# A change to a kernel

A Trainium2 kernel in raw Bass. Each change is traced through the code before it is run; then its result is given, and at the end why.

## The inputs

The reference program's inputs, by name, type and shape:

~~~text
x: float32 [32, 128, 128]
ctx_1024: float32 [32, 128, 128]
mask_BxS2_fk1: float32 [32, 128]
L0_xattn_Wq: float32 [128, 128]
L0_xattn_bq: float32 [128]
L0_xattn_Wk: float32 [128, 128]
L0_xattn_bk: float32 [128]
L0_xattn_Wv: float32 [128, 128]
L0_xattn_bv: float32 [128]
L0_xattn_Wo: float32 [128, 128]
L0_xattn_bo: float32 [128]
L0_ffn_gate_w: float32 [32, 128]
L0_ffn_w1: float32 [32, 128, 96]
L0_ffn_w3: float32 [32, 128, 96]
L0_ffn_w2: float32 [32, 96, 128]
L0_ffn_e_bias: float32 [32]
L1_xattn_Wq: float32 [128, 1024]
L1_xattn_Wk: float32 [128, 1024]
L1_xattn_Wv: float32 [128, 1024]
L1_xattn_Wo: float32 [1024, 128]
L1_ffn_gate_w: float32 [128, 8]
L1_ffn_w1: float32 [8, 128, 64]
L1_ffn_w3: float32 [8, 128, 64]
L1_ffn_w2: float32 [8, 64, 128]
L1_ffn_ws1: float32 [128, 128]
L1_ffn_ws3: float32 [128, 128]
L1_ffn_ws2: float32 [128, 128]
~~~

## The kernel

This version passes the check below. Parts that the changes do not touch are left out, as marked.

~~~python
import concourse.bass as bass
from concourse import mybir
from contextlib import ExitStack
import math
import numpy as np
F32 = mybir.dt.float32
F32R = mybir.dt.float32r
F16 = mybir.dt.float16
I32 = mybir.dt.int32
U32 = mybir.dt.uint32
ACT = mybir.ActivationFunctionType
ALU = mybir.AluOpType
AX = mybir.AxisListType
B, S, D = 32, 128, 128
P = 128
H = 16
D0, D1 = D // H, 64
GB = 4
G = B // GB
EPS = 1e-5
E0, I0, K0 = 32, 96, 4
E1, I1, K1, HS = 8, 64, 2, 128
# ... lines 23 to 25 left out
NONE = -1e30
# ... lines 27 to 34 left out
    g, at = divmod(s + FILL0, 8)
# ... lines 36 to 42 left out
def attention0(nc, mem, psum, x_all, ctx_all, const, w, dram, ctx_rows):
    NP = 2 * B
    FIRST, LAST = -FILL0, NP + 5
    scale = float(np.float32(1.0) / np.sqrt(np.float32(D0)))
    lifted = LN_LIFT / scale
    def sb(name, shape, dt=F32):
        return mem.enter_context(nc.sbuf_tensor(f"{name}_a0", shape, dt))
    def sem(name):
        return mem.enter_context(nc.semaphore(f"{name}_a0"))
    ident = const["ident"]
# ... lines 53 to 64 left out
    rden, att, att_t = sb("rden", [P, H]), sb("att", [P, D]), sb("att_t", [P, D])
# ... lines 66 to 75 left out
    s_rden, s_att, s_att_mm, s_att_t, s_out, s_x = (sem(n) for n in ("rden", "att", "att_mm", "att_t", "out", "x"))
# ... lines 77 to 417 left out
    for kind, lag in (("y", 13), ("l", 14), ("m", 17)):
# ... lines 419 to 421 left out
def places1(first, last):
    place, n = {}, 0
# ... lines 424 to 428 left out
    return place
def grading(nc, mem):
    def sb(name, shape, dt=F32):
        return mem.enter_context(nc.sbuf_tensor(f"{name}_c1", shape, dt))
    tiles = {"xhat2": sb("xhat2", [P, GB, D]), "stats2": sb("stats2", [P, GB, 6]), "meanvar2": sb("meanvar2", [P, GB, 2]),
# ... lines 434 to 443 stand in the diff
    scale = float(np.float32(1.0) / np.sqrt(np.float32(HD)))
    place = places1(FIRST, LAST)
    def sb(name, shape, dt=F32):
        return mem.enter_context(nc.sbuf_tensor(f"{name}_a1", shape, dt))
    def sem(name):
        return mem.enter_context(nc.semaphore(f"{name}_a1"))
    ident, sel, mask = const["ident"], w["sel"], const["mask"]
# ... lines 451 to 462 left out
    att, att_t = sb("att", [P, 2, 512]), sb("att_t", [P, 1024])
    T_BANK, M_BANK, PV = psum[:, 0:2, :], psum[:, 2:4, :], psum[:, 4:6, 0:4 * (HD + 1)]
    SHARED = [psum[:, 6 + n, :] for n in range(RING1)]
    s_set, s_stats, s_mv, s_var, s_rstd, s_xhat = (sem(n) for n in ("set", "stats", "mv", "var", "rstd", "xhat"))
    s_keys, s_vals = [sem(f"keys{n}") for n in range(2)], [sem(f"vals{n}") for n in range(2)]
    s_full, s_upper, s_free = ([sem(f"{n}{i}") for i in range(RING1)] for n in ("full", "upper", "free"))
    s_mm, s_max, s_sc, s_exp, s_pv = (sem(n) for n in ("max_mm", "max", "scores", "exp", "pv"))
    s_den, s_rden, s_att = sem("den"), sem("rden"), sem("att")
    s_fetch, s_add, s_whole = [sem(f"fetch{n}") for n in range(NF1)], sem("add"), sem("whole")
# ... lines 472 to 478 stand in the diff
        b, half = n
        return q[:, b // GB % 2, 4 * half:4 * half + 4, b % GB * P:(b % GB + 1) * P]
# ... lines 481 to 487 stand in the diff
                    sp.wait_ge(s_sc, 8 * (g - 2) + 8)
                for n in range(2):
                    for part, k_half in enumerate((k_a, k_b)):
                        sp.dma_start(k_half[:, g % 2, 4 * n:4 * n + 4, :], keys[g, n, :, part]).then_inc(s_keys[g % 2], 16)
                if g >= 2:
# ... lines 493 to 498 stand in the diff
                bank, n = place[item]
                pe.wait_ge(s_free[bank], n + 1)
            def scores(s):
                b, j = divmod(s, 2)
                tok, par = slice(b % GB * P, (b % GB + 1) * P), b // GB % 2
                await_free(("nmt", b))
                if s:
                    pe.wait_ge(s_exp, s)
                for i in range(4):
                    ch = 4 * j + i
                    for hi_q, hi_k in ((True, True), (False, True), (True, False)):
                        for part in range(2):
                            rows = slice(64 * part, 64 * part + 64)
# ... lines 512 to 514 left out
                    for part in range(2):
                        rows = slice(64 * part, 64 * part + 64)
# ... lines 517 to 519 left out
            def maxima(s):
# ... lines 521 to 527 left out
                for i in range(4):
                    for part in range(2):
                        rows = slice(64 * part, 64 * part + 64)
# ... lines 531 to 547 left out
            def shared(item):
                kind, n = item
                bank, count = place[item]
# ... lines 551 to 556 left out
                elif kind == "q":
                    await_free(("x", n[0]))
                    w_hi, w_lo = w["wq"]
                    for i in range(4):
                        cols, part = slice((4 * n[1] + i) * P, (4 * n[1] + i + 1) * P), o[:, i * P:(i + 1) * P]
# ... lines 562 to 568 left out
                elif kind == "l":
                    await_free(("y", n))
                    for t in range(GB):
                        tok = slice((n * GB + t) * P, (n * GB + t + 1) * P)
                        scored = o[:, t * E1:(t + 1) * E1]
                        nc.tensor.matmul(scored, y[0][:, tok], gate[0][:, :], start=True, stop=False)
                        nc.tensor.matmul(scored, y[0][:, tok], gate[1][:, :], start=False, stop=False)
                        last_ = nc.tensor.matmul(scored, y[1][:, tok], gate[0][:, :], start=False, stop=True)
# ... lines 577 to 584 stand in the diff
                elif kind == "att":
                    b, j = divmod(n, 2)
                    pe.wait_ge(s_att, n + 1)
                    for m in range(4):
                        last_ = nc.tensor.transpose(o[:, m * P:(m + 1) * P],
                                                    att[:, j, m * P:(m + 1) * P], ident[:])
                else:
                    await_free(("att", 2 * n))
                    await_free(("att", 2 * n + 1))
# ... lines 594 to 610 left out
        def _(act):
            def exponentials(s):
# ... lines 613 to 616 left out
                nc.scalar.activation(probs[:, s % 3, :], pair, ACT.Exp, scale=scale).then_inc(s_exp, 1)
            def shared(item):
                kind, n = item
                bank, count = place[item]
# ... lines 621 to 623 left out
                act.wait_ge(s_full[bank], count + 1)
                if kind == "x":
                    nc.scalar.activation(x_hi[:, :], o[:, 0:P], ACT.Copy).then_inc(s_upper[bank], 1)
                elif kind == "q":
                    if n[0] >= 2 * GB:
                        act.wait_ge(s_sc, 2 * (n[0] - 2 * GB) + 2)
                    nc.scalar.activation(queries(q_a, n), o.rearrange("p (c k) -> p c k", k=P), ACT.Copy).then_inc(s_upper[bank], 1)
                elif kind == "y":
                    nc.scalar.activation(y[0][:, n * 512:(n + 1) * 512], o, ACT.Copy).then_inc(s_upper[bank], 1)
                elif kind == "l":
                    if n:
                        act.wait_ge(s_comb, n)
                    nc.scalar.activation(expo[:, :, :], o[:, 0:GB * E1].rearrange("p (t e) -> p t e", e=E1), ACT.Exp,
# ... lines 637 to 646 stand in the diff
                    nc.scalar.activation(negmax_t[:, n % 2, :], o[:, 0:P], ACT.Copy).then_inc(s_free[bank], 1)
                else:
                    b, j = divmod(n, 2)
                    if j == 0 and b:
                        out_bank, out_n = place[("out", b - 1)]
                        act.wait_ge(s_full[out_bank], out_n + 1)
                    nc.scalar.activation(att_t[:, 512 * j:512 * j + 512], o, ACT.Copy).then_inc(s_free[bank], 1)
# ... lines 654 to 661 left out
        def _(dve):
# ... lines 663 to 668 left out
                    last_ = nc.vector.scalar_tensor_tensor(x_b, fetched[:, b % NF1, k, :], chosen["share"][:, b, k:k + 1], x_b,
                                                           ALU.mult, ALU.add)
                    last_.then_inc(s_add if k < K0 - 1 else s_whole, 1)
            def statistics(b):
                dve.wait_ge(s_whole, b + 1)
                nc.vector.bn_stats(stats[:, :], x_all[:, b * D:(b + 1) * D]).then_inc(s_stats, 1)
                dve.wait_ge(s_stats, b + 1)
                if b >= 2:
                    dve.wait_ge(s_xhat, b - 1)
                nc.vector.bn_aggr(meanvar[:, b % 2, :], stats[:, :]).then_inc(s_mv, 1)
            def shared(item):
# ... lines 680 to 686 stand in the diff
                    x_b = x_all[:, n * D:(n + 1) * D]
# ... lines 688 to 694 stand in the diff
                elif kind == "q":
                    last_ = nc.vector.tensor_tensor(queries(q_b, n), o.rearrange("p (c k) -> p c k", k=P), queries(q_a, n),
                                                    ALU.subtract)
# ... lines 698 to 705 stand in the diff
                dve.wait_ge(s_mm, s + 1)
                if j == 0 and b >= 2:
                    bank, n = place[("nmt", b - 2)]
# ... lines 709 to 712 left out
            def attention_out(s):
# ... lines 714 to 723 left out
                dst = att[:, j, :].rearrange("p (i n d) -> p n i d", n=2, d=HD)
# ... lines 725 to 727 left out
            def after(instruction):
                done[0] += 1
                instruction.then_inc(s_choice, 1)
                dve.wait_ge(s_choice, done[0])
# ... lines 732 to 743 left out
            def grade(g):
                bank, n = place[("l", g)]
                dve.wait_ge(s_free[bank], n + 1)
# ... lines 747 to 756 left out
            def share(g):
                after(nc.vector.scalar_tensor_tensor(earned[:, :, :], marked[:, :, 0:E1], 1.5 * NONE, biased[:, :, 0:E1],
                                                     ALU.is_lt, ALU.mult))
                after(nc.vector.tensor_reduce(total[:, :], earned[:, :, :], AX.X, ALU.add))
                after(nc.vector.reciprocal(total[:, :], total[:, :]))
# ... lines 762 to 779 stand in the diff
                    shared(item)
                if 0 <= s - 1 < NP:
                    attention_out(s - 1)
# ... lines 783 to 854 left out
                nc.tensor.transpose(bank[n][:, 0:rows], raw[name], const["ident"][0:rows, 0:rows]).then_inc(s_mm, 1)
# ... lines 856 to 878 left out
def experts0(nc, mem, psum, x_all, ctx_all, const, w, a, dram, chosen, later, kept, last):
    rows_x, rows_y = dram
    keys, vals = kept
    ident = const["ident"]
    def sb(name, shape, dt=F32):
        return mem.enter_context(nc.sbuf_tensor(f"{name}_x0", shape, dt))
    def sem(name):
        return mem.enter_context(nc.semaphore(f"{name}_x0"))
# ... lines 887 to 895 left out
    with ExitStack() as routing:
        def rt(name, shape, dt=F32):
            return routing.enter_context(nc.sbuf_tensor(f"{name}_r0", shape, dt))
        def rsem(name):
            return routing.enter_context(nc.semaphore(f"{name}_r0"))
# ... lines 901 to 906 left out
        half = rt("half", [P, 192], F16)
        ABOVE, UP_TO, BELOW = half[:, 0:128], half[0:E0, 128:160], half[0:E0, 160:192]
        ones16, zeros = rt("ones16", [P, P], F16), rt("zeros", [P, 2, 2 * D], F16)
# ... lines 910 to 913 left out
        rows = rt("rows", [P, 2, GB, 2, D], F16)
        turned = rt("turned", [P, 2, GB, 2, P], F16)
        score, biased = rt("score", [P, 2, GB, E0]), rt("biased", [P, GB, E0 + 4])
        top8, top, marked = rt("top8", [P, GB, 8]), rt("top", [P, GB, 8]), rt("marked", [P, GB, E0 + 4])
        mark = rt("mark", [P, 2, GB, E0], F16)
        earned, total, comb = rt("earned", [P, GB, E0]), rt("total", [P, GB]), rt("comb", [P, GB, E0])
# ... lines 920 to 936 left out
        CNT, ROW, PAD_COUNT = psum[:, 4, 0:128], psum[:, 4, 128:508], psum[:, 4, 508:509]
# ... lines 938 to 953 left out
        with nc.Block() as block:
# ... lines 955 to 1034 left out
                        nc.tensor.matmul(o, turned[:, g % 2, t, 0, :], w["gate"][0][:, :], start=True, stop=False)
                        nc.tensor.matmul(o, turned[:, g % 2, t, 0, :], w["gate"][1][:, :], start=False, stop=False)
                        last_ = nc.tensor.matmul(o, turned[:, g % 2, t, 1, :], w["gate"][0][:, :], start=False, stop=True)
# ... lines 1038 to 1154 left out
            def _(dve):
                done = [0]
                def after(instruction):
                    done[0] += 1
                    instruction.then_inc(s_c, 1)
                    dve.wait_ge(s_c, done[0])
# ... lines 1161 to 1230 left out
                    after(nc.vector.tensor_reduce(chosen["share"][:, g * GB:(g + 1) * GB, :], same[:, :, :, :], AX.X, ALU.add))
                def split(n, views):
                    src, hi, lo = views
# ... lines 1234 to 1286 left out
            def _(pool):
# ... lines 1288 to 1299 left out
                for g in range(G):
# ... lines 1301 to 1304 left out
                    for t in range(GB):
# ... lines 1306 to 1311 left out
                        for k in range(K0):
                            nc.gpsimd.indirect_dma_start(
                                rows_x, bass.IndirectOffsetOnAxis(ap=index[:, g * GB + t, k:k + 1], axis=0),
                                rows[:, g % 2, t, :, :].rearrange("p h d -> p (h d)"), None).then_inc(s_scatter[g % 2], 16)
    LAG = 2
    with ExitStack() as tiles:
        def tl(name, shape, dt=F32):
            return tiles.enter_context(nc.sbuf_tensor(f"{name}_t0", shape, dt))
        def tsem(name):
            return tiles.enter_context(nc.semaphore(f"{name}_t0"))
        listed = tl("listed", [P, 4, 2, 2, 2 * D], F16)
        turned = tl("turned", [P, 2, 2, 2, TILE], F16)
# ... lines 1324 to 1334 stand in the diff
        s_listed, s_store = [tsem(f"listed{n}") for n in range(4)], [tsem(f"store{n}") for n in range(2)]
        XT = [psum[:, n, :].bitcast(F16) for n in range(2)]
        GT, UP, Y = ([psum[:, n + m, :] for m in range(2)] for n in (2, 4, 6))
        with nc.Block() as block:
            @block.sync
            def _(sp):
# ... lines 1341 to 1356 left out
                for n, name in ((0, "1"), (1, "3")):
                    sp.dma_start(raw_last[:, n, 0:routed].rearrange("p (e i) -> p e i", i=I1),
                                 a["L1_ffn_w" + name].rearrange("e h i -> h e i")).then_inc(s_last, 16)
                    sp.dma_start(raw_last[:, n, routed:NF], a["L1_ffn_ws" + name]).then_inc(s_last, 16)
                sp.dma_start(raw_last[:, 2, 0:routed].rearrange("p (c d) -> p c d", d=D),
# ... lines 1362 to 1368 stand in the diff
                sp.wait_ge(s_store[1], 16 * (PAIRS // 2))
            @block.tensor
            def _(pe):
# ... lines 1372 to 1401 left out
                def down(q):
# ... lines 1403 to 1405 left out
                    for i in range(2):
                        hi = record_flat[0:I0, 4 * I0:][:, bass.ds(at[q, i], D)]
                        lo = record_flat[0:I0, 4 * I0 + D:][:, bass.ds(at[q, i], D)]
                        for j in range(2):
                            n = 2 * i + j
                            o, cols = Y[q % 2][:, n * D:(n + 1) * D], slice(n * P, (n + 1) * P)
# ... lines 1412 to 1426 left out
            def _(act):
                def finish(q):
# ... lines 1429 to 1431 left out
                    nc.scalar.activation(result[:, q % 2, :, :].rearrange("p i d -> p (i d)"), Y[q % 2][:, :],
                                         ACT.Copy).then_inc(s_result, 1)
# ... lines 1434 to 1436 left out
                for q in range(PAIRS + LAG + 1):
                    if q < PAIRS:
                        act.wait_ge(s_gate, q + 1)
                        if q >= 2:
                            act.wait_ge(s_hid, q - 1)
                        nc.scalar.activation(gate[:, q % 2, :], GT[q % 2][0:I0, :], ACT.Silu).then_inc(s_silu, 1)
# ... lines 1443 to 1449 stand in the diff
                        act.wait_ge(s_hid, q + 1)
                        if q >= 3:
                            act.wait_ge(s_down, q - 2)
                        nc.scalar.activation(h_hi[:, q % 3, :], hidden[:, q % 2, :], ACT.Copy).then_inc(s_hh, 1)
            @block.vector
            def _(dve):
# ... lines 1456 to 1474 left out
                        last_ = nc.vector.tensor_copy(chosen["row"][:, :, :], packed8[:, :, 0:K0])
                    last_.then_inc(s_packed, 1)
                copy(0)
                for q in range(PAIRS):
# ... lines 1479 to 1481 left out
                    dve.wait_ge(s_silu, q + 1)
                    if q >= 2:
                        dve.wait_ge(s_hl, q - 1)
                    nc.vector.tensor_tensor(hidden[:, q % 2, :], UP[q % 2][0:I0, :], gate[:, q % 2, :],
                                            ALU.mult).then_inc(s_hid, 1)
                    if q % 2 == 1 and 5 <= q < 5 + 2 * 7:
                        pack(q // 2 - 2)
                    if q % 4 == 0 and 12 <= q < 12 + 4 * len(lowers):
                        dve.wait_ge(s_last_hi, q // 4 - 2)
                        src, hi = uppers[q // 4 - 3]
                        nc.vector.tensor_tensor(lowers[q // 4 - 3], src, hi, ALU.subtract)
            @block.gpsimd
            def _(pool):
                for q in range(PAIRS):
# ... lines 1496 to 1498 left out
                    nc.gpsimd.tensor_tensor(h_lo[:, q % 3, :], hidden[:, q % 2, :], h_hi[:, q % 3, :],
                                            ALU.subtract).then_inc(s_hl, 1)
# ... lines 1501 to 1507 stand in the diff
        return mem.enter_context(nc.semaphore(f"{name}_f1"))
# ... lines 1509 to 1532 stand in the diff
            def up(n):
                g, k = units[n]
                a, cols = slice(k * P, (k + 1) * P), slice(g * 512, (g + 1) * 512)
                if n >= 2:
                    pe.wait_ge(s_silu, n - 1)
                for (hi, lo), dst, done in ((w["w1"], GATE[n % 2], s_g), (w["w3"], UP[n % 2], s_u)):
                    if done is s_u and n >= 2:
                        pe.wait_ge(s_hid, n - 1)
# ... lines 1541 to 1555 stand in the diff
                a = slice(k * P, (k + 1) * P)
                pe.wait_ge(s_wl, n + 1)
                if k == 0 and g >= 2:
                    pe.wait_ge(s_x, g - 1)
# ... lines 1560 to 1566 left out
                last_.then_inc(s_y, 1)
# ... lines 1568 to 1570 left out
                    last_ = nc.tensor.transpose(SPARE[:, t * P:(t + 1) * P], xhat2[:, t, :], const["ident"][:])
                last_.then_inc(s_full, 1)
            def logits_late():
                pe.wait_ge(s_free, 1)
                hi, lo = w["gate"]
                for t in range(GB):
                    tok = slice(((G - 1) * GB + t) * P, ((G - 1) * GB + t + 1) * P)
                    o = SPARE[:, t * E1:(t + 1) * E1]
                    nc.tensor.matmul(o, y[0][:, tok], hi[:, :], start=True, stop=False)
                    nc.tensor.matmul(o, y[0][:, tok], lo[:, :], start=False, stop=False)
                    last_ = nc.tensor.matmul(o, y[1][:, tok], hi[:, :], start=False, stop=True)
                last_.then_inc(s_full, 1)
# ... lines 1583 to 1590 stand in the diff
                    up(n)
                if n >= 2:
                    down(n - 2)
# ... lines 1594 to 1600 left out
        def _(act):
            def upper(n):
                g, k = units[n]
                if n >= WRING:
                    act.wait_ge(s_y, n - WRING + 1)
                if k < ROUTED:
                    act.wait_ge(s_a, shares(n) + 1)
                    src = weighted[:, n % 3, :]
                else:
                    act.wait_ge(s_hid, n + 1)
                    src = hidden[:, n % 3, :]
                nc.scalar.activation(w_hi[:, n % WRING, :], src, ACT.Copy).then_inc(s_wh, 1)
            for n in range(len(units)):
                act.wait_ge(s_g, n + 1)
                if n >= 2:
                    act.wait_ge(s_hid, n - 1)
                nc.scalar.activation(gate_act[:, n % 2, :], GATE[n % 2], ACT.Silu).then_inc(s_silu, 1)
                if n:
                    upper(n - 1)
                if n == 3:
                    act.wait_ge(s_full, 1)
                    nc.scalar.activation(y[0][:, LATE], SPARE, ACT.Copy).then_inc(s_upper, 1)
                if n == 5:
                    act.wait_ge(s_full, 2)
                    nc.scalar.activation(expo[:, :, :], SPARE[:, 0:GB * E1].rearrange("p (t e) -> p t e", e=E1), ACT.Exp,
# ... lines 1626 to 1633 stand in the diff
            def add(g):
                dve.wait_ge(s_y, CHUNKS * g + CHUNKS)
                rows = x_all[:, g * 512:(g + 1) * 512]
                nc.vector.tensor_tensor(rows, YB[g % 2], rows, ALU.add).then_inc(s_x, 1)
            done = [1 + 8 * (G - 1)]
            def after(instruction):
                done[0] += 1
                instruction.then_inc(s_choice, 1)
                dve.wait_ge(s_choice, done[0])
# ... lines 1643 to 1651 left out
            def grade_late():
                dve.wait_ge(s_free, 2)
# ... lines 1654 to 1660 left out
                for t in range(GB):
                    last_ = nc.vector.match_replace(marked[:, t, :], top[:, t, :], biased[:, t, :], 2.0 * NONE)
                after(last_)
            def share_late():
                after(nc.vector.scalar_tensor_tensor(earned[:, :, :], marked[:, :, 0:E1], 1.5 * NONE, biased[:, :, 0:E1],
# ... lines 1666 to 1674 stand in the diff
                dve.wait_ge(s_silu, n + 1)
                dve.wait_ge(s_u, n + 1)
                if n >= 3:
# ... lines 1678 to 1687 stand in the diff
                    dve.wait_ge(s_upper, 1)
                    nc.vector.tensor_tensor(y[1][:, LATE], SPARE, y[0][:, LATE], ALU.subtract).then_inc(s_free, 1)
                if n == 5:
# ... lines 1691 to 1699 stand in the diff
            def normal_late():
                pool.wait_ge(s_mv2, G)
                nc.gpsimd.tensor_tensor(vareps2[:, :], meanvar2[:, :, 1], const["eps"][:, :].broadcast_to([P, GB]),
# ... lines 1703 to 1713 left out
            for n, (g, k) in enumerate(units):
                pool.wait_ge(s_wh, n + 1)
                src = weighted if k < ROUTED else hidden
                nc.gpsimd.tensor_tensor(w_lo[:, n % WRING, :], src[:, n % 3, :], w_hi[:, n % WRING, :],
# ... lines 1718 to 1729 stand in the diff
        psum = mem.enter_context(nc.psum_tensor("psum", [P, 8, 512], F32))
        bank = [psum[:, i, :] for i in range(8)]
        x_all = sb("x_all", [P, B * D])
        ctx_all = sb("ctx_all", [P, B * D])
# ... lines 1734 to 1740 stand in the diff
        s_in, s_mk = (mem.enter_context(nc.semaphore(n)) for n in ("inputs", "mask_tr"))
        bo0 = sb("bo0", [P, D])
        const["s_power"] = mem.enter_context(nc.semaphore("power_set"))
        maskt = sb("mask_rows", [B, P])
        const["s_rest"] = mem.enter_context(nc.semaphore("inputs_rest"))
        s_raw = mem.enter_context(nc.semaphore("raw_in"))
# ... lines 1747 to 1751 left out
        with nc.Block() as block:
            @block.sync
            def _(sp):
                def rows(t, first, last):
                    return t[:, first * D:last * D].rearrange("p (b d) -> p b d", d=D)
                x_rows, ctx_rows = a["x"].rearrange("b s d -> s b d"), a["ctx_1024"].rearrange("b s d -> s b d")
                sp.dma_start(rows(x_all, 0, GB), x_rows[:, 0:GB, :]).then_inc(s_in, 16)
                for dst, src in ((const["ident"][:, :], a["c_ident"]), (raw0["wq"], a["L0_xattn_Wq"]),
                                 (raw0["wk"], a["L0_xattn_Wk"]), (raw0["wv"], a["L0_xattn_Wv"]),
                                 (raw0["wo"], a["L0_xattn_Wo"]), (raw0["gate"], a["L0_ffn_gate_w"]),
# ... lines 1762 to 1769 stand in the diff
            def _(pe):
                pe.wait_ge(s_raw, 16 * 10)
                pe.wait_ge(s_in, 16 * 4)
                nc.tensor.transpose(bank[0][:, 0:B], maskt[:, :], const["ident"][0:B, 0:B]).then_inc(s_mk, 1)
            @block.vector
            def _(dve):
                nc.vector.memset(const["eps"][:, :], EPS)
                nc.vector.memset(const["unit"][:, :], 1.0)
                nc.vector.memset(const["ones"][:, :], 0.0).then_inc(const["s_power"], 1)
# ... lines 1779 to 1784 left out
        with ExitStack() as scope:
            def sc(name, shape, dt=F32):
                return scope.enter_context(nc.sbuf_tensor(name, shape, dt))
            w = {n: (sc(f"{n}0_hi", [P, P], F32R), sc(f"{n}0_lo", [P, P], F32R)) for n in ("wq", "wk", "wv")}
            w |= {"wo": sc("wo0", [P, D]), "bias": bias0, "bo": bo0, "gate": gate0}
            layer0_weights(nc, scope, bank, const, w, raw0, s_raw)
            attention0(nc, scope, psum, x_all, ctx_all, const, w, spill, a["ctx_1024"].rearrange("b s d -> s b d"))
        first.close()
# ... lines 1793 to 1813 stand in the diff
    ident = np.eye(P, dtype=f)
    rows = np.arange(P)
# ... lines 1816 to 1826 stand in the diff
    route[0:E0, 128:160] = e[:, None] <= e[None, :]
    route[0:E0, 160:192] = TILE * (e[:, None] < e[None, :])
    route[:, 192:224] = e * STRIDE + 1
    route[:, 224:256] = TILE * e
    route[:, 256:256 + TILES] = np.arange(TILES)
    route[:, 256 + TILES:256 + 2 * TILES] = TILE * np.arange(TILES)
# ... lines 1833 to 1840 stand in the diff
    nc = bacc.Bacc("TRN2", target_bir_lowering=False, num_devices=1)
    arrays = {n: np.ascontiguousarray(v) for n, v in inputs.items()}
    arrays.update(constants())
    args = {n: nc.dram_tensor(n, v.shape, F32, kind="ExternalInput").ap() for n, v in arrays.items()}
    out = nc.dram_tensor("out", (B, S, D), F32, kind="ExternalOutput").ap()
    spill = (nc.dram_tensor("narrow_q", (2, P, 2, 512), F16, kind="Internal").ap(),
             nc.dram_tensor("narrow_k", (2, P, 2, 512), F16, kind="Internal").ap())
    kept = (nc.dram_tensor("keys1", (G, 2, P, 2, 4, 512), F16, kind="Internal").ap(),
# ... lines 1849 to 1854 stand in the diff
~~~

## The check

Each version is built for the chip and then run in the instruction-level simulator with its race detector on. The run must end, and the outputs must be finite and agree with the reference within bounds. A version can fail by a data race, a semaphore race, a deadlock, NaN or inf, wrong values, a read of memory that it has not written, or a refusal by the build. The simulator fills memory that was never written with NaN and refuses most reads of bytes that still belong to an earlier tile. The race detector takes semaphore waits and drains, with what follows from them, as order. Queue order serves between TensorE's matmuls and transposes, except in the row-tile case below; on another engine it does not order a compute instruction's write after an earlier compute instruction's read, whatever the distance. It also counts as data races, when nothing orders them, two engines on one PSUM bank and 32-partition quadrant, reads included; two matmuls from different row tiles of one tiling mode into one bank and quadrant; and two Pool instructions in which different Q7 cores both read or both write the same 16 partitions, the cores being counted from each operand's start partition. A wait on an engine's compute instruction covers its earlier compute instructions. Most reads of SBUF or PSUM bytes last written under another tensor's name are refused, padding included.

## Change 1, to the kernel above

~~~diff
--- before.py
+++ after.py
@@ -434,10 +434,10 @@
              "vareps2": sb("vareps2", [P, GB]), "rstd2": sb("rstd2", [P, GB]), "expo": sb("expo", [P, GB, E1]),
              "biased": sb("biased", [P, GB, E1 + 4]), "top8": sb("top8", [P, GB, 8]), "top": sb("top", [P, GB, 8]),
              "marked": sb("marked", [P, GB, E1 + 4]), "earned": sb("earned", [P, GB, E1]), "total": sb("total", [P, GB]),
-             "comb": sb("comb", [P, GB, 2, 16]), "comb_up": sb("comb_up", [32, 512], F16)}
+             "comb": sb("comb", [P, GB, E1]), "comb_rows": sb("comb_rows", [E1, 512])}
     names = ("stats2", "mv2", "rstd2", "xhat2", "choice", "comb")
     return tiles, [mem.enter_context(nc.semaphore(f"{n}_c1")) for n in names]
-def attention1(nc, mem, psum, x_all, const, w, rows_y, chosen, kept, gate, y, comb_t, graded):
+def attention1(nc, mem, psum, x_all, const, w, rows_y, chosen, kept, gate, y, spread, graded):
     NP = 2 * B
     FIRST, LAST = -10, NP + 3
     HD = D1
@@ -472,7 +472,8 @@
     tiles, (s_stats2, s_mv2, s_rstd2, s_xhat2, s_choice, s_comb) = graded
     xhat2, stats2, meanvar2, vareps2, rstd2 = (tiles[n] for n in ("xhat2", "stats2", "meanvar2", "vareps2", "rstd2"))
     expo, biased, top8, top, marked = (tiles[n] for n in ("expo", "biased", "top8", "top", "marked"))
-    earned, total, comb, comb_up = (tiles[n] for n in ("earned", "total", "comb", "comb_up"))
+    earned, total, comb, comb_rows = (tiles[n] for n in ("earned", "total", "comb", "comb_rows"))
+    share_rows, first_share, s_kept, s_first = spread
     def lane(part, i):
         return slice(part * 512 + i * P, part * 512 + (i + 1) * P)
     def queries(q, n):
@@ -481,7 +482,7 @@
     with nc.Block() as block:
         @block.sync
         def _(sp):
-            for g in range(G):
+            def load_keys_values(g):
                 if g == 1:
                     sp.wait_ge(s_mm, 1)
                 if g >= 2:
@@ -493,6 +494,23 @@
                     sp.wait_ge(s_pv, 8 * (g - 2) + 8)
                 for n in range(2):
                     sp.dma_start(v_x[:, g % 2, 2 * n:2 * n + 2, :, :], vals[g, n]).then_inc(s_vals[g % 2], 16)
+            def keep_shares(g):
+                bank, n = place[("m", g)]
+                sp.wait_ge(s_free[bank], n + 1)
+                if g:
+                    sp.wait_ge(s_kept, 16 * g)
+                sp.dma_start(share_rows[g], comb_rows[:, :]).then_inc(s_kept, 16)
+            for g in range(G + 3):
+                if g < G:
+                    load_keys_values(g)
+                if 0 <= g - 3 < G - 1:
+                    keep_shares(g - 3)
+                if g == 4:
+                    sp.wait_ge(s_kept, 16)
+                    for half in range(2):
+                        sp.dma_start(*share_parts(share_rows, first_share, 0, half)).then_inc(s_first, 16)
+            sp.wait_ge(s_kept, 16 * (G - 1))
+            sp.wait_ge(s_first, 32)
         @block.tensor
         def _(pe):
             def await_free(item):
@@ -577,8 +595,7 @@
                 elif kind == "m":
                     pe.wait_ge(s_comb, n + 1)
                     for t in range(GB):
-                        last_ = nc.tensor.transpose(o[0:32, t * P:(t + 1) * P],
-                                                    comb[:, t, :, :].rearrange("p a e -> p (a e)"), ident[:])
+                        last_ = nc.tensor.transpose(o[0:E1, t * P:(t + 1) * P], comb[:, t, :], ident[:])
                 elif kind == "nmt":
                     pe.wait_ge(s_max, 2 * n + 2)
                     last_ = nc.tensor.transpose(o[:, 0:P], negmax[:, n % 2, :], ident[:])
@@ -637,10 +654,8 @@
                                          scale=-1.0).then_inc(s_free[bank], 1)
                 elif kind == "m":
                     if n:
-                        old_bank, old = place[("m", n - 1)]
-                        act.wait_ge(s_free[old_bank], old + 1)
-                    nc.scalar.activation(comb_up[:, :], o[0:32, :], ACT.Copy,
-                                         scale=const["low_comb1"][:, :]).then_inc(s_upper[bank], 1)
+                        act.wait_ge(s_kept, 16 * n)
+                    nc.scalar.activation(comb_rows[:, :], o[0:E1, :], ACT.Copy).then_inc(s_free[bank], 1)
                 elif kind == "nmt":
                     if n >= 2:
                         act.wait_ge(s_sc, 2 * (n - 2) + 2)
@@ -680,7 +695,7 @@
                 kind, n = item
                 bank, count = place[item]
                 o = SHARED[bank]
-                if kind in ("nmt", "att", "l"):
+                if kind in ("nmt", "att", "l", "m"):
                     return
                 if kind == "out":
                     dve.wait_ge(s_full[bank], count + 1)
@@ -688,7 +703,7 @@
                     last_ = nc.vector.tensor_tensor(x_b, o[:, 0:D], x_b, ALU.add)
                 else:
                     uppers = sum(1 for i, (bk, c) in place.items()
-                                 if bk == bank and c <= count and i[0] in ("x", "q", "y", "m"))
+                                 if bk == bank and c <= count and i[0] in ("x", "q", "y"))
                     dve.wait_ge(s_upper[bank], uppers)
                 if kind == "x":
                     last_ = nc.vector.tensor_tensor(x_lo[:, :], o[:, 0:P], x_hi[:, :], ALU.subtract)
@@ -698,8 +713,6 @@
                 elif kind == "y":
                     tok = slice(n * 512, (n + 1) * 512)
                     last_ = nc.vector.tensor_tensor(y[1][:, tok], o, y[0][:, tok], ALU.subtract)
-                elif kind == "m":
-                    last_ = nc.vector.tensor_tensor(comb_t[0:32, n * 512:(n + 1) * 512], o[0:32, :], comb_up[:, :], ALU.subtract)
                 last_.then_inc(s_free[bank], 1)
             def maxima(s):
                 b, j = divmod(s, 2)
@@ -762,18 +775,13 @@
                 if g:
                     bank, n = place[("m", g - 1)]
                     dve.wait_ge(s_full[bank], n + 1)
-                for half in range(2):
-                    last_ = nc.vector.tensor_tensor(comb[:, :, half, 0:E1], earned[:, :, :],
-                                                    total[:, :].unsqueeze(2).broadcast_to([P, GB, E1]), ALU.mult)
+                last_ = nc.vector.tensor_tensor(comb[:, :, :], earned[:, :, :],
+                                                total[:, :].unsqueeze(2).broadcast_to([P, GB, E1]), ALU.mult)
                 last_.then_inc(s_comb, 1)
             nc.vector.memset(negmax[:, :, :], 0.0).then_inc(s_set, 1)
             dve.wait_ge(s_set, 1)
             nc.vector.memset(biased[:, :, E1:E1 + 4], NONE)
-            nc.vector.memset(top[:, :, K1:8], NONE)
-            nc.vector.memset(comb[:, :, :, :], 1.0)
-            for row in range(32, P, 32):
-                last_ = nc.vector.memset(comb_t[row:row + 32, :], 0.0)
-            after(last_)
+            after(nc.vector.memset(top[:, :, K1:8], NONE))
             for s in range(FIRST, LAST):
                 head, tail = work1(s)
                 for item in head:
@@ -1324,11 +1332,11 @@
         gate, hidden = tl("gate", [I0, 2, 512]), tl("hidden", [I0, 2, 512])
         h_hi, h_lo = tl("h_hi", [I0, 3, 512], F16), tl("h_lo", [I0, 3, 512], F16)
         result = tl("result", [P, 2, 4, D])
-        raw_last, raw_gate, raw_pick = tl("raw_last", [P, 3, NF]), tl("raw_gate", [P, E1]), tl("raw_pick", [P, CHUNKS, P])
+        raw_last, raw_gate = tl("raw_last", [P, 3, NF]), tl("raw_gate", [P, E1])
         s_last, s_last_hi, s_packed = tsem("last"), tsem("last_hi"), tsem("packed")
         packed, packed8 = tl("packed", [P, B, E0]), tl("packed8", [P, B, 8])
         uppers = [(raw_last[:, n, :], last[name][0][:, :]) for n, name in enumerate(("w1", "w3", "w2"))]
-        uppers += [(raw_gate[:, :], last["gate"][0][:, :]), (raw_pick[:, :, :], last["pick"][:, :, :])]
+        uppers += [(raw_gate[:, :], last["gate"][0][:, :])]
         lowers = [last[name][1][:, :] for name in ("w1", "w3", "w2", "gate")]
         s_turn, s_turned, s_gate, s_up, s_silu, s_hid, s_hh, s_hl, s_down, s_result = (
             tsem(n) for n in ("turn", "turned", "gate", "up", "silu", "hid", "h_hi", "h_lo", "down", "result"))
@@ -1362,7 +1370,6 @@
                              a["L1_ffn_w2"].rearrange("e i h -> (e i) h").rearrange("(c p) h -> p c h", p=P)).then_inc(s_last, 16)
                 sp.dma_start(raw_last[:, 2, routed:NF], a["L1_ffn_ws2"]).then_inc(s_last, 16)
                 sp.dma_start(raw_gate[:, :], a["L1_ffn_gate_w"]).then_inc(s_last, 16)
-                sp.dma_start(raw_pick[:, :, :], a["c_pick1"]).then_inc(s_last, 16)
                 for q in range(4, PAIRS):
                     load(q)
                 sp.wait_ge(s_store[0], 16 * (PAIRS // 2))
@@ -1443,7 +1450,7 @@
                     if q >= LAG + 1:
                         finish(q - LAG - 1)
                     if q % 4 == 2 and 8 <= q < 8 + 4 * len(uppers):
-                        act.wait_ge(s_last, 16 * 8)
+                        act.wait_ge(s_last, 16 * 7)
                         src, hi = uppers[q // 4 - 2]
                         nc.scalar.activation(hi, src, ACT.Copy).then_inc(s_last_hi, 1)
                     if q < PAIRS:
@@ -1501,7 +1508,10 @@
 NF = E1 * I1 + HS
 CHUNKS = NF // P
 WRING = 5
-def ffn1(nc, mem, bank, x_all, w, y, comb_t, out, const, graded):
+def share_parts(share_rows, tile, g, half):
+    src = share_rows[g].rearrange("(k e) n -> e k n", e=2)[half].unsqueeze(0)
+    return tile[half * I1:half * I1 + I1, :, :], src.broadcast_to([I1, E1 // 2, 512])
+def ffn1(nc, mem, bank, x_all, w, y, spread, out, const, graded):
     def sb(name, shape, dt=F32):
         return mem.enter_context(nc.sbuf_tensor(f"{name}_f1", shape, dt))
     def sem(name):
@@ -1509,24 +1519,24 @@
     gate_act, hidden = sb("gate_act", [P, 2, 512]), sb("hidden", [P, 3, 512])
     weighted = sb("weighted", [P, 3, 512])
     w_hi, w_lo = sb("w_hi", [P, WRING, 512], F16), sb("w_lo", [P, WRING, 512], F16)
-    s_g, s_silu, s_u, s_cm, s_a, s_wh, s_wl, s_y, s_x, s_hid = (
-        sem(n) for n in ("gate_mm", "silu", "up_mm", "comb_mm", "weighed", "weighed_hi", "weighed_lo", "down", "x", "hid"))
+    s_g, s_silu, s_u, s_a, s_wh, s_wl, s_y, s_x, s_hid = (
+        sem(n) for n in ("gate_mm", "silu", "up_mm", "weighed", "weighed_hi", "weighed_lo", "down", "x", "hid"))
     s_store = sem("store")
+    share_rows, first_share, s_kept, s_first = spread
+    share = [first_share] + [sb(f"share{g}", [P, E1 // 2, 512]) for g in range(1, G)]
+    s_share = [s_first] + [sem(f"share{g}") for g in range(1, G)]
     s_full, s_upper, s_free = (sem(n) for n in ("last_full", "last_upper", "last_free"))
     tiles, (s_stats2, s_mv2, s_rstd2, s_xhat2, s_choice, s_comb) = graded
     xhat2, stats2, meanvar2, vareps2, rstd2 = (tiles[n] for n in ("xhat2", "stats2", "meanvar2", "vareps2", "rstd2"))
     expo, biased, top8, top, marked = (tiles[n] for n in ("expo", "biased", "top8", "top", "marked"))
-    earned, total, comb, comb_up = (tiles[n] for n in ("earned", "total", "comb", "comb_up"))
-    GATE, UP, CB, YB = [bank[0], bank[1]], [bank[2], bank[3]], [bank[4], bank[5]], [bank[6], bank[7]]
+    earned, total, comb, comb_rows = (tiles[n] for n in ("earned", "total", "comb", "comb_rows"))
+    GATE, UP, YB = [bank[0], bank[1]], [bank[2], bank[3]], [bank[6], bank[7]]
     SPARE = bank[5]
     LATE = slice((G - 1) * 512, G * 512)
     ROUTED = CHUNKS - 1
     units = [(g, k) for g in range(G) for k in range(CHUNKS)]
     def shares(n):
         return n // CHUNKS * ROUTED + min(n % CHUNKS, ROUTED)
-    TWO = 4 * ROUTED
-    def share_bank(m):
-        return CB[0 if m < TWO else m % 2]
     with nc.Block() as block:
         @block.tensor
         def _(pe):
@@ -1541,15 +1551,6 @@
                     nc.tensor.matmul(dst, hi[:, a], y[0][:, cols], start=True, stop=False)
                     nc.tensor.matmul(dst, lo[:, a], y[0][:, cols], start=False, stop=False)
                     nc.tensor.matmul(dst, hi[:, a], y[1][:, cols], start=False, stop=True).then_inc(done, 1)
-                if k < ROUTED:
-                    m = shares(n)
-                    if 1 <= m <= TWO:
-                        pe.wait_ge(s_a, m)
-                    elif m == TWO + 1:
-                        pe.wait_ge(s_free, 3)
-                    elif m:
-                        pe.wait_ge(s_a, m - 1)
-                    nc.tensor.matmul(share_bank(m), w["pick"][:, k, :], comb_t[:, cols], start=True, stop=True).then_inc(s_cm, 1)
             def down(n):
                 g, k = units[n]
                 hi, lo = w["w2"]
@@ -1583,8 +1584,7 @@
             def shares_late():
                 pe.wait_ge(s_comb, G)
                 for t in range(GB):
-                    last_ = nc.tensor.transpose(SPARE[0:32, t * P:(t + 1) * P],
-                                                comb[:, t, :, :].rearrange("p a e -> p (a e)"), const["ident"][:])
+                    last_ = nc.tensor.transpose(SPARE[0:E1, t * P:(t + 1) * P], comb[:, t, :], const["ident"][:])
                 last_.then_inc(s_full, 1)
             for n in range(len(units) + 2):
                 if n < len(units):
@@ -1626,8 +1626,7 @@
                                          scale=-1.0).then_inc(s_free, 1)
                 if n == 8:
                     act.wait_ge(s_full, 3)
-                    nc.scalar.activation(comb_up[:, :], SPARE[0:32, :], ACT.Copy,
-                                         scale=const["low_comb1"][:, :]).then_inc(s_upper, 1)
+                    nc.scalar.activation(comb_rows[:, :], SPARE[0:E1, :], ACT.Copy).then_inc(s_upper, 1)
             upper(len(units) - 1)
         @block.vector
         def _(dve):
@@ -1666,9 +1665,8 @@
                                                      ALU.is_lt, ALU.mult))
                 after(nc.vector.tensor_reduce(total[:, :], earned[:, :, :], AX.X, ALU.add))
                 after(nc.vector.reciprocal(total[:, :], total[:, :]))
-                for half in range(2):
-                    last_ = nc.vector.tensor_tensor(comb[:, :, half, 0:E1], earned[:, :, :],
-                                                    total[:, :].unsqueeze(2).broadcast_to([P, GB, E1]), ALU.mult)
+                last_ = nc.vector.tensor_tensor(comb[:, :, :], earned[:, :, :],
+                                                total[:, :].unsqueeze(2).broadcast_to([P, GB, E1]), ALU.mult)
                 last_.then_inc(s_comb, 1)
             statistics_late()
             for n, (g, k) in enumerate(units):
@@ -1678,10 +1676,10 @@
                     dve.wait_ge(s_wl, n - 2)
                 nc.vector.tensor_tensor(hidden[:, n % 3, :], UP[n % 2], gate_act[:, n % 2, :], ALU.mult).then_inc(s_hid, 1)
                 if k < ROUTED:
-                    m = shares(n)
                     dve.wait_ge(s_hid, n + 1)
-                    dve.wait_ge(s_cm, m + 1)
-                    nc.vector.tensor_tensor(weighted[:, n % 3, :], share_bank(m), hidden[:, n % 3, :], ALU.mult).then_inc(s_a, 1)
+                    if k == 0:
+                        dve.wait_ge(s_share[g], 32)
+                    nc.vector.tensor_tensor(weighted[:, n % 3, :], share[g][:, k, :], hidden[:, n % 3, :], ALU.mult).then_inc(s_a, 1)
                 if k == 2 and g:
                     add(g - 1)
                 if n == 3:
@@ -1691,9 +1689,6 @@
                     grade_late()
                 if n == 6:
                     share_late()
-                if n == 8:
-                    dve.wait_ge(s_upper, 2)
-                    nc.vector.tensor_tensor(comb_t[0:32, LATE], SPARE[0:32, :], comb_up[:, :], ALU.subtract).then_inc(s_free, 1)
             add(G - 1)
         @block.gpsimd
         def _(pool):
@@ -1718,12 +1713,21 @@
                                         ALU.subtract).then_inc(s_wl, 1)
         @block.sync
         def _(sp):
+            def load_shares(g):
+                for half in range(2):
+                    sp.dma_start(*share_parts(share_rows, share[g], g, half)).then_inc(s_share[g], 16)
+            for g in range(1, G - 1):
+                load_shares(g)
+            sp.wait_ge(s_upper, 2)
+            sp.dma_start(share_rows[G - 1], comb_rows[:, :]).then_inc(s_kept, 16)
+            sp.wait_ge(s_kept, 16 * G)
+            load_shares(G - 1)
             for g in range(G):
                 sp.wait_ge(s_x, g + 1)
                 sp.dma_start(out[:, g * GB:(g + 1) * GB, :],
                              x_all[:, g * GB * D:(g + 1) * GB * D].rearrange("p (b d) -> p b d", d=D)).then_inc(s_store, 16)
             sp.wait_ge(s_store, 16 * G)
-def program(nc, a, out, spill, lists, kept):
+def program(nc, a, out, spill, lists, kept, shares):
     with ExitStack() as mem:
         def sb(name, shape, dt=F32):
             return mem.enter_context(nc.sbuf_tensor(name, shape, dt))
@@ -1734,7 +1738,6 @@
         const = {
             "ident": sb("ident", [P, P]), "power": sb("power", [P, 1]), "ones": sb("ones", [P, P]), "eps": sb("eps", [P, 1]),
             "mask": sb("mask", [P, B]), "unit": sb("unit", [P, H]),
-            "low_comb1": sb("low_comb1", [32, 1]),
         }
         gate0 = sb("gate0_hi", [P, E0], F16), sb("gate0_lo", [P, E0], F16)
         chosen = {"row": sb("chosen_row", [P, B, K0], U32), "share": sb("chosen_share", [P, B, K0])}
@@ -1762,8 +1765,7 @@
                                  (raw0["bv"], a["L0_xattn_bv"].unsqueeze(1)), (raw0["bo"], a["L0_xattn_bo"].unsqueeze(0)),
                                  (bias0[:, 0:1], a["L0_xattn_bq"].unsqueeze(1)), (bias0[:, 1:2], a["L0_xattn_bk"].unsqueeze(1))):
                     sp.dma_start(dst, src).then_inc(s_raw, 16)
-                for dst, src in ((rows(ctx_all, 0, GB), ctx_rows[:, 0:GB, :]), (maskt[:, :], a["mask_BxS2_fk1"]),
-                                 (const["low_comb1"][:, :], a["c_low_comb1"])):
+                for dst, src in ((rows(ctx_all, 0, GB), ctx_rows[:, 0:GB, :]), (maskt[:, :], a["mask_BxS2_fk1"])):
                     sp.dma_start(dst, src).then_inc(s_in, 16)
                 sp.dma_start(rows(x_all, GB, B), x_rows[:, GB:B, :]).then_inc(const["s_rest"], 16)
             @block.tensor
@@ -1793,21 +1795,22 @@
         def at(name, shape, dt=F16):
             return mem.enter_context(nc.sbuf_tensor(name, shape, dt))
         last = {n: (at(f"{n}f_hi", [P, NF]), at(f"{n}f_lo", [P, NF])) for n in ("w1", "w3", "w2")}
-        last |= {"gate": (at("gate1_hi", [P, E1]), at("gate1_lo", [P, E1])), "pick": at("pick1", [P, CHUNKS, P])}
+        last |= {"gate": (at("gate1_hi", [P, E1]), at("gate1_lo", [P, E1]))}
         attending = ExitStack()
         later = {"wq": tuple(attending.enter_context(nc.sbuf_tensor(f"wq1_{n}", [P, H * D1], F16)) for n in ("hi", "lo")),
                  "wo": attending.enter_context(nc.sbuf_tensor("wo1", [P, H * D1 // P, D], F32)),
                  "sel": attending.enter_context(nc.sbuf_tensor("sel1", [P, 8, P], F16))}
         with ExitStack() as scope:
             experts0(nc, scope, psum, x_all, ctx_all, const, {"gate": gate0}, a, lists, chosen, later, kept, last)
-        comb_t = attending.enter_context(nc.sbuf_tensor("comb_t", [P, B * S], F16))
+        spread = (shares, attending.enter_context(nc.sbuf_tensor("share0", [P, E1 // 2, 512], F32)),
+                  *(attending.enter_context(nc.semaphore(n)) for n in ("shares_kept", "shares_first")))
         graded = grading(nc, attending)
         halves = ctx_all[:, :].bitcast(F16)
         y = halves[:, 0:B * S], halves[:, B * S:2 * B * S]
         with ExitStack() as scope:
-            attention1(nc, scope, psum, x_all, const, later, lists[1], chosen, kept, last["gate"], y, comb_t, graded)
+            attention1(nc, scope, psum, x_all, const, later, lists[1], chosen, kept, last["gate"], y, spread, graded)
         with ExitStack() as scope:
-            ffn1(nc, scope, bank, x_all, last, y, comb_t, out.rearrange("b s d -> s b d"), const, graded)
+            ffn1(nc, scope, bank, x_all, last, y, spread, out.rearrange("b s d -> s b d"), const, graded)
         attending.close()
 def constants():
     f = np.float32
@@ -1816,11 +1819,6 @@
     sel1 = np.zeros((P, 8, P), f)
     for m in range(8):
         sel1[rows % 64 == m, m, :] = 1
-    pick1 = np.zeros((P, (E1 * I1 + HS) // P, P), f)
-    for n in range(E1 * I1 + HS):
-        e = n // I1 if n < E1 * I1 else E1
-        for h in range(2):
-            pick1[h * 16 + e, n // P, n % P] = 1
     route = np.zeros((P, 256 + 2 * TILES + 2), f)
     route[:, 0:128] = rows[:, None] < rows[None, :]
     e = np.arange(E0)
@@ -1833,8 +1831,7 @@
     for n in range(2):
         route[:, 256 + 2 * TILES + n] = rows % E0 * STRIDE + (rows // E0 * 2 + n) * WINDOW
     return {"c_ident": ident, "c_sel1": sel1,
-            "c_pick1": pick1, "c_route": route,
-            "c_low_comb1": (np.arange(32) >= 16).astype(f)[:, None]}
+            "c_route": route}
 def kernel(**inputs):
     import concourse.bacc as bacc
     from concourse.bass_utils import run_bass_kernel_spmd
@@ -1849,6 +1846,7 @@
             nc.dram_tensor("values1", (G, 2, P, 2, H, D1 + 1), F32, kind="Internal").ap())
     lists = (nc.dram_tensor("rows_x", (E0 * STRIDE + TILE, 2 * D), F16, kind="Internal").ap(),
              nc.dram_tensor("rows_y", (TILES * TILE, D), F32, kind="Internal").ap())
-    program(nc, args, out, spill, lists, kept)
+    shares = nc.dram_tensor("shares1", (G, E1, 512), F32, kind="Internal").ap()
+    program(nc, args, out, spill, lists, kept, shares)
     r = run_bass_kernel_spmd(nc, [arrays], core_ids=[0])
     return r.results[0]["out"]
~~~

### Trace

1. The diff, hunk by hunk.
- `grading`: `comb` becomes [P, GB, E1]; `comb_up` becomes `comb_rows` [8, 512] F32.
- `attention1`: `spread` is unpacked. SP gains `keep_shares` and the load of `first_share`, with `s_kept` and `s_first`. PE transposes to `o[0:E1]`. ACT copies "m" to `comb_rows` and increments `s_free`. DVE drops "m", one memset group and the doubled product.
- `experts0`: `raw_pick`, its DMA and its `uppers` entry go; `s_last` wait becomes 16 * 7.
- `ffn1`: `share_parts`, seven tiles `share1..7` and their semaphores arrive; `CB`, `s_cm`, the pick matmul and the last `comb_t` subtraction go; SP loads shares.
- `program`: `low_comb1` and its DMA on `s_in` go; `pick` and `comb_t` go; `share0` and two semaphores arrive.
- `constants` and `kernel`: two inputs go; DRAM `shares1` (8, 8, 512) arrives.

2. `comb_rows` in attention. ACT writes it for m(n) after `act.wait_ge(s_kept, 16 * n)`, then increments `s_free[bank]`. SP waits `s_free[bank], n + 1` and issues the store. For n = 0 there is no earlier reader. For n = 1 the wait of 16 means store 0 has landed. For n = 6 the wait is 96, six stores. Could two stores mix in `s_kept`? Store g is issued only after `sp.wait_ge(s_kept, 16 * g)`, so one is in flight at a time. The full 16 means landed data in the Trainium skill's DMA page. This closes on that wait.

3. SP order. Iterations g = 0..10; stores 0..6 occur at g = 3..9. Could `keep_shares(g - 3)` hold back the keys of g + 1? With `("m", 17)` and `LAST` = 67, m(6) must fall at s at most 66; m(g) near 8g + 17 fits, giving 65. At g = 4, store 1 waits for about s = 25, while keys 5 are needed at about s = 40 and their own `s_sc` wait is 32. In the other direction, m(1) on ACT needs store 0, issued at g = 3 after `s_sc` 16, ahead of s = 25. No cycle appears; `places1` itself is left out, so the exact steps rest on the lag.

4. First share load. At g = 4, `sp.wait_ge(s_kept, 16)` is already implied by store 1's wait, so row 0 is in DRAM. Two loads raise `s_first` to 32, and SP waits for 32 at the end. `share_parts` with half h and k takes expert 2k + h and fills partitions 64h..64h+63. Chunk k row r belongs to expert (128k + r) // 64 = 2k + r // 64. The mapping is right, and the repeated dimension is on the source, which the DMA page allows.

5. "m" bookkeeping. DVE returns for "m", and `uppers` no longer counts it; ACT no longer increments `s_upper` for it and increments `s_free` once. The sums agree. `comb` is rewritten by DVE only after `dve.wait_ge(s_full[bank], n + 1)` of m(g - 1). The removed memsets filled the spare columns of `comb` and the spare rows of `comb_t`; the pick matmul and `comb_t` are gone, so no reader of them remains. The initial `after` is still one, matching `done = [1 + 8 * (G - 1)]`.

6. `experts0`. DMAs on `s_last`: two times two, w2, ws2 and gate, giving 7, equal to 16 * 7. `uppers` has 4 entries, at q = 10, 14, 18, 22 on `q % 4 == 2` with 8 <= q < 24. `lowers` waits at q = 12, 16, 20, 24 for 1, 2, 3, 4. This closes.

7. `ffn1`. Unit 0 waits `s_share[0]` = `s_first` for 32. Groups 1 to 6 load rows already kept before the previous block ended. Group 7: ACT at n = 8 writes `comb_rows` and makes `s_upper` 2; SP stores, waits 16 * 8 = 128, and loads. DVE needs it at n = 35. `SPARE` at the last transposes: `s_comb` G follows `grade_late`, which waits `s_free` 2, after ACT's exponential read. The removed PE waits guarded `CB` and `comb_t`, which are gone; `GATE` and `UP` keep `s_silu` and `s_hid`. `weighted[n % 3]` is protected by `dve.wait_ge(s_wl, n - 2)`. All close.

8. Space. The seven new tiles are 8192 bytes each, 57344 bytes. The printed large tiles of that phase are `x_all` and `ctx_all` 32768, weights 7680, attention weights 10240, `share0` 8192 and work tiles 26624, with about 5000 of grading tiles. The total is near 148000, far below 208 KiB. `share0` replaces `comb_t` at the same 8192 bytes.

9. Startup block of `program`. The removed pair `(const["low_comb1"][:, :], a["c_low_comb1"])` was one DMA on `s_in`. Does the count that PE waits for still agree? Before the change SP issued x rows (1), ctx rows (2), mask (3) and `low_comb1` (4): 64. After it, the loop has two pairs, so x, ctx and mask give 3 * 16 = 48. The consumer, outside the hunk and unaltered, is `pe.wait_ge(s_in, 16 * 4)`, that is 64.

10. Can another increment supply the missing 16? `x_all` from GB on goes to `const["s_rest"]`. The list before it goes to `s_raw`: ident, wq, wk, wv, wo, gate, bv, bo, bq, bk, 10 entries, matching `pe.wait_ge(s_raw, 16 * 10)`. SP's body is printed in full. Lines 1747 to 1751 and 1779 to 1784 are left out, but the old four DMAs made exactly 64; a fifth increment elsewhere would have left the old wait able to pass before the mask landed, so the old constant fits the four printed ones alone.

11. Consequence. PE stays at `s_in` >= 64 with the value 48. The transpose of `maskt` never issues and `s_mk` never rises. PE cannot leave the first block, so neither `layer0_weights` nor anything later can complete. This depends on no schedule.

12. Weighing. The new DRAM path, the ring of one `comb_rows` and the late share load all close on printed waits. The one fault is the stale count on `s_in`, met in the very first block on every run. The forecast is a hang with PE waiting for a fourth input DMA that no longer exists.

Verdict before the run: it deadlocks (chance of passing: 3 in 100).

### Result

The version deadlocked.

~~~text
DeadlockException: Deadlock detected!
simulate(): machine quiescent with 8 timeline(s) still parked — deadlock:
  Core 0: PE is stuck at I-70 (Matmult, kernel.py:1775): inputs (Sem100) is 48 and must be >= 64. Everything found on this core that adds to it has run; SP I-64 (DMACopy, kernel.py:1769) is the last in program order.
  Core 0: ACT is stuck at I-86 (EventSemaphore, just before kernel.py:870): barrier_Pool_Activation_PE_DVE_SP_release (Sem97) is 0 and must be >= 1. PL I-95 (EventSemaphore) would add 4, but comes 1 instruction after I-94, where PL is stuck; 6 more instructions would add to it.
  Core 0: DVE is stuck at I-81 (TensorCopy, kernel.py:1786): mask_tr (Sem101) is 0 and must be >= 1. PE I-70 (Matmult, kernel.py:1775) would add 1, but PE is stuck at it.
  Core 0: SP is stuck at I-92 (EventSemaphore, just after kernel.py:1770): barrier_Pool_Activation_PE_DVE_SP_release (Sem97) is 0 and must be >= 1. PL I-95 (EventSemaphore) would add 4, but comes 1 instruction after I-94, where PL is stuck; 6 more instructions would add to it.
  Core 0: PL is stuck at I-94 (EventSemaphore): barrier_Pool_Activation_PE_DVE_SP_gather (Sem96) is 2 and must be >= 4. SP I-140 (Drain, just before kernel.py:82) would add 1, but comes 1 instruction after I-92, where SP is stuck; 25 more instructions would add to it.
~~~

## Trying a fix

Step 9 found this fault: PE's Matmult waits for `inputs` >= 64 where three DMAs leave 48, and DVE's wait on `mask_tr` follows from it. The repair must lower the stale count to `16 * 3`; restoring the `low_comb1` DMA would undo the change.

~~~diff
--- before.py
+++ after.py
@@ -1772,5 +1772,5 @@
             def _(pe):
                 pe.wait_ge(s_raw, 16 * 10)
-                pe.wait_ge(s_in, 16 * 4)
+                pe.wait_ge(s_in, 16 * 3)
                 nc.tensor.transpose(bank[0][:, 0:B], maskt[:, :], const["ident"][0:B, 0:B]).then_inc(s_mk, 1)
             @block.vector
~~~

With three DMAs on `s_in`, 48 is the full total, so the wait still covers `maskt` and the transpose can issue. The patch adds no increment and no space. The risk lies in parts the hang hid: `s_kept`, the partition-broadcast loads of `share_rows` and the late group. Their printed waits order each write before its reader, and `s_last` at `16 * 7` matches its DMAs, so only left-out lines leave real doubt. Chance of passing: 88 in 100.

The patched version stopped with an error in the simulator.

~~~text
RuntimeError: Attempt to update semaphore #139 share6_f1 but uncleared and last updated by x_a0
~~~

### A second try, on top of the first

The first fault is gone: the run now gets beyond the startup wait on `inputs`, and a second fault that the hang hid shows. The message says that #139, now `share6_f1`, still carries updates of `x_a0`, a semaphore of the closed `attention0` scope. Change 1 drops `s_cm` but adds `s_kept`, `s_first` and `share1` to `share7`: eight more names net. Likely the allocator ran out of fresh numbers at `share6` and handed out released ones; `share7` and the three `last_` semaphores come after it. A repair that saves names must save at least those five. Carrying the loads on `s_first` saves seven. Several groups in flight on one count could satisfy a wait early, so SP has to wait for each pair before it issues the next.

~~~diff
--- before.py
+++ after.py
@@ -1525,5 +1525,4 @@
     share_rows, first_share, s_kept, s_first = spread
     share = [first_share] + [sb(f"share{g}", [P, E1 // 2, 512]) for g in range(1, G)]
-    s_share = [s_first] + [sem(f"share{g}") for g in range(1, G)]
     s_full, s_upper, s_free = (sem(n) for n in ("last_full", "last_upper", "last_free"))
     tiles, (s_stats2, s_mv2, s_rstd2, s_xhat2, s_choice, s_comb) = graded
@@ -1679,5 +1678,5 @@
                     dve.wait_ge(s_hid, n + 1)
                     if k == 0:
-                        dve.wait_ge(s_share[g], 32)
+                        dve.wait_ge(s_first, 32 * g + 32)
                     nc.vector.tensor_tensor(weighted[:, n % 3, :], share[g][:, k, :], hidden[:, n % 3, :], ALU.mult).then_inc(s_a, 1)
                 if k == 2 and g:
@@ -1716,5 +1715,6 @@
             def load_shares(g):
                 for half in range(2):
-                    sp.dma_start(*share_parts(share_rows, share[g], g, half)).then_inc(s_share[g], 16)
+                    sp.dma_start(*share_parts(share_rows, share[g], g, half)).then_inc(s_first, 16)
+                sp.wait_ge(s_first, 32 * g + 32)
             for g in range(1, G - 1):
                 load_shares(g)
~~~

The seven `share` semaphores vanish, leaving one net addition over the kernel that passed. `s_first` enters `ffn1` at 32 with SP having waited for it; each pair raises it by 32, and the next pair follows SP's wait, so DVE's count `32 * g + 32` names exactly its groups. The late load still needs only `s_upper` 2 from unit 8. The doubt left is how numbers are handed out, which is not printed. Chance of passing: 87 in 100.

The patched version passed the check.

The run confirms the lowered startup count and `s_first` carried through all eight groups; it was not run on a chip. Number exhaustion stays a likely reading. The patch cures the faults but adds order: SP finishes each pair before the next, so groups 1 to 6 lose their overlapping loads, and the wait after group 7 needlessly holds back the output stores. The late load also stands behind SP's wait on `s_kept` and now behind those for the pairs of groups 1 to 6, which the second try's "needs only `s_upper` 2" leaves out. The first try's "only left-out lines leave real doubt" missed the semaphore budget.

## Why change 1 failed

The first fault is arithmetic in the code: a wait for at least a count can pass only if the remaining increments supply it. The passing kernel had four DMAs on `s_in`, so 64 was exact; a count of three DMAs still covers `maskt`. A chip would hang as well: the Trainium skill's page on hangs names unsatisfiable semaphore waits as a usual cause.

The second fault's rule is that a semaphore number taken over from a closed scope with a count left on it must be cleared before a new name raises it, since that count could satisfy a new wait early. The Trainium skill's quick reference gives 256 hardware semaphores per NeuronCore. Likely the earlier version's fewer names kept it on fresh numbers; how numbers are handed out is not printed, but fewer names removed the error. One semaphore may serve several loads in flight where the wait counts them all, as it counts both loads of a pair here. A load's increment that a wait for other loads does not count must be ordered after that wait or after the increments that it counts; SP's wait for each pair gives the second.

The trace in hindsight. Steps 9 to 11 decided the first failure, and they hold. Step 12 is false where it says "The one fault is the stale count on `s_in`": a semaphore fault lay behind it. Step 8 counted bytes and no step counted semaphores, though step 1 lists the new ones. Step 7's orderings were sound, but its "All close" left out whether the seven `share` semaphores started from a clear number.

Step 3 rested on the left-out body of `places1` and on "m(g) near 8g + 17", a guess at exact steps. The patched version keeps `keep_shares`, the single `comb_rows` and the share tiles, and it passed, so the doubt about a cycle in step 3 is closed there for the simulator only.

To carry over. When a change removes a DMA that increments a shared semaphore, find every wait on that semaphore, also outside the changed lines, and recount 16 times the DMAs that remain against each constant. When it adds semaphores, count them too, together with those of closed scopes, whose numbers must be cleared before they serve again if a count is left on them.
